# A change to a kernel

A Trainium2 kernel in Tile for eight cores. Each change is traced through the code before it is run; then its result is given, and at the end why.

## The inputs

From the reference program:

~~~python
kernel_name = 'mk_cond_seq_d4_seqx_r4_68aaa9'
~~~

The reference program's inputs, by name, type and shape, before any split over the cores:

~~~text
x: bfloat16 [16, 256, 256]
cond_256: bfloat16 [16, 64]
fside_BxS_0: bfloat16 [16, 256]
L0_cond_Wd: bfloat16 [128, 256]
L0_cond_bd: bfloat16 [128]
L0_cond_Wu: bfloat16 [256, 128]
L0_cond_bu: bfloat16 [256]
L0_cond_Wdd: bfloat16 [32768, 64]
L0_cond_bdd: bfloat16 [32768]
L0_cond_Wdu: bfloat16 [32768, 64]
L0_cond_bdu: bfloat16 [32768]
L1_cond_weight: bfloat16 [256]
L1_cond_bias: bfloat16 [256]
L1_cond_lin_w: bfloat16 [256, 64]
L1_cond_lin_b: bfloat16 [256]
L2_cond_W_t1: bfloat16 [256, 64]
L2_cond_b_t1: bfloat16 [256]
L2_cond_W_t2: bfloat16 [256, 256]
L2_cond_b_t2: bfloat16 [256]
L2_cond_W_c: bfloat16 [1536, 256]
L2_cond_b_c: bfloat16 [1536]
L2_cond_W_qkv: bfloat16 [768, 256]
L2_cond_b_qkv: bfloat16 [768]
L2_cond_W_o: bfloat16 [256, 256]
L2_cond_b_o: bfloat16 [256]
L2_cond_W_f1: bfloat16 [1024, 256]
L2_cond_b_f1: bfloat16 [1024]
L2_cond_W_f2: bfloat16 [256, 1024]
L2_cond_b_f2: bfloat16 [256]
L3_cond_norm_w: bfloat16 [256, 64]
L3_cond_up_w: bfloat16 [2048, 256]
L3_cond_down_w: bfloat16 [256, 1024]
~~~

## The kernel

This version passes the check below. Parts that the changes do not touch are left out, as marked.

~~~python
from concourse import mybir
import concourse.bass as bass
from concourse.masks import make_identity
BF = mybir.dt.bfloat16
F32 = mybir.dt.float32
F16 = mybir.dt.float16
I32 = mybir.dt.int32
U16 = mybir.dt.uint16
AF = mybir.ActivationFunctionType
OP = mybir.AluOpType
AX = mybir.AxisListType
SH = ("core_a", "core_b", "hbm")
GROUPS = [list(range(8))]
SHIFT = 44.0
def input_shard_spec():
    return {
        "x": (SH, None, None),
        "L0_cond_Wdd": (SH, None),
        "L0_cond_Wdu": (SH, None),
    }
def _n(ap):
    n = 1
    for d in ap.shape[1:]:
        n *= d
    return n
def _esize(ap):
    return 4 if ap.dtype in (F32, I32) else 2
class _Name:
    def __init__(self, name):
        self.name = name
class Bank:
    def __init__(self, rec, proto, pair):
        self.rec, self.pair, self.phys, self.left, self.end = rec, pair, None, 0, 0.0
        self.use = {}
        rec.count += 1
        self.tensor = _Name(f"ps_v{rec.count}")
        self.view = View(self, proto, ())
class View:
    def __init__(self, bank, proto, path):
        self.bank, self.proto, self.path = bank, proto, path
        self.tensor, self.shape, self.dtype = bank.tensor, proto.shape, proto.dtype
    def _then(self, f):
        return View(self.bank, f(self.proto), self.path + (f,))
    def __getitem__(self, k):
        return self._then(lambda a: a[k])
    def rearrange(self, p, **kw):
        return self._then(lambda a: a.rearrange(p, **kw))
    def bitcast(self, dt):
        return self._then(lambda a: a.bitcast(dt))
    def real(self):
        a = self.bank.phys
        for f in self.path:
            a = f(a)
        return a
class Rec:
    WAIT, COST = 0.11, 2
    PAD = 384
    HOP = 0.13
    def __init__(self, nc):
        self.nc = nc
        self.ops = []
        self.acc = {}
        self.free = {}
        self.now = 0.0
        self.direct = False
        self.cols = {2: 1536, 3: 2048}
        self.probe = None
        self.weight = 0.0
        self.count = 0
        self.singles = {}
# ... lines 71 to 78 left out
        self.tensor = _Eng(self, "tensor")
    def bank(self, proto, pair=False):
        b = Bank(self, proto, pair)
        self.pairs += pair
        return b.view
    def _place(self, b):
        if b.pair:
            c = [(max(self.singles[(i, 0)], self.singles[(i, 1)]), (i,)) for i in range(2) if (i, 0) in self.singles and (i, 1) in self.singles]
        else:
            c = [(t, k) for k, t in self.singles.items() if not (self.pairs and len(k) == 2)]
        return min(c, key=lambda e: (e[0], str(e[1])), default=None)
    def _take(self, b, k):
        b.at, b.phys = k, self.base[k]
        for j in [(k[0], 0), (k[0], 1)] if b.pair else [k]:
            del self.singles[j]
    def _drop(self, b):
        self.pairs -= b.pair
        for j in [(b.at[0], 0), (b.at[0], 1)] if b.pair else [b.at]:
            self.singles[j] = b.end
    def _span(self, ap):
        if isinstance(ap, View):
            return ap.tensor.name, 0, 4096
        row, sz = ap.ap[0][0], _esize(ap)
        if not isinstance(ap.offset, int):
            return ap.tensor.name, 0, 1 << 20
        lo = (ap.offset % row) if row else ap.offset
        hi = lo + sum(st * (n - 1) for st, n in ap.ap[1:]) + 1
        lo, hi = lo * sz, hi * sz
        if ap.tensor.name.startswith("ps_"):
            return ap.tensor.name, 0, 4096
        return ap.tensor.name, lo, hi
    def add(self, eng, dur, fn, reads, writes, after=()):
        if self.direct:
            return fn()
# ... lines 113 to 116 left out
        deps = {j for j in after if isinstance(j, int)}
        for ap, wr in [(a, False) for a in reads] + [(a, True) for a in writes]:
            name, lo, hi = self._span(ap)
            lst = self.acc.setdefault(name, [])
            keep = []
            for e in lst:
                l, h, j, w = e
                if l < hi and lo < h and (w or wr) and j != i:
                    deps.add(j)
                    if wr and lo <= l and h <= hi and j != i:
                        continue
                keep.append(e)
            keep.append((lo, hi, i, wr))
            self.acc[name] = keep
        self.ops.append(dict(e=eng, d=dur, fn=fn, deps=deps, w=self.weight, end=None, done=False))
        w = writes[0] if writes else None
        if w is not None and w.dtype == BF and w.shape[0] == 128 and 128 <= _n(w) <= 512 and not w.tensor.name.startswith("ps_"):
# ... lines 134 to 143 left out
    def pick(self, *calls):
        if self.direct:
            return calls[0]()
        i = calls[0]()
        o = self.ops[i]
        o["alt"] = [(o["e"], o["d"], o["fn"])]
        for c in calls[1:]:
            self.probe = []
            c()
            o["alt"].append(tuple(self.probe[0]))
            self.probe = None
        return i
    def arrive(self, ap, t):
        i = self.add("dma", 0.0, None, [], [ap])
        self.ops[i]["end"] = t
        self.ops[i]["done"] = True
    def _pe(self, t, cols, rows):
        w = int((t + 8.83) / 3.41333)
        self.cols[w] = self.cols.get(w, 0) + cols * rows
        d = cols * (0.000513 if self.cols.get(w - 1, 0) >= 3150 else 0.000833)
        return max(0.027, d * (0.5 if rows < 0.5 else 1.0))
    def _enough(self, t):
        return self.cols.get(int((t + 8.83) / 3.41333), 0) >= 6400
    def _spare(self, t):
        for k, free in self.singles.items():
            if free + self.HOP < t:
                src = max(((e, j) for e, j in self.recent if e + self.HOP <= t), default=(0.0, None))[1]
                src = self.zer[:] if src is None else self.srcs[src]
                n = _n(src)
                self.nc.tensor.matmul(self.base[k][:, 0:n], self.zer[:, 0:128], src, start=True, stop=True)
                self.singles[k] = t
                return n
        return 0
    def flush(self):
        ops = self.ops
# ... lines 179 to 192 left out
        while ready:
# ... lines 194 to 220 left out
            for b in o["banks"]:
                if b.phys is None:
                    self._take(b, self._place(b)[1])
                    if b.pair and self.PAD:
                        self.nc.tensor.matmul(b.phys[:, 0, 0:self.PAD], self.zer[:, 0:128], self.zer[:, 0:self.PAD], start=True, stop=True)
                        st += self._pe(st, self.PAD, 1.0)
            if o["e"] == "tensor":
# ... lines 228 to 233 left out
            o["end"] = st + o["d"]
            o["done"] = True
            self.free[o["e"]] = o["end"]
            o["fn"]()
# ... lines 238 to 250 left out
class _Eng:
    PE_COL = 0.00056
    def __init__(self, rec, name):
        self.rec, self.name = rec, name
    def __getattr__(self, op):
        def call(*args, after=(), **kw):
            real = getattr(getattr(self.rec.nc, self.name), op)
            isap = lambda a: type(a).__name__ in ("AP", "View")
            writes = [a for a in (args[0], kw.get("accum_out")) if isap(a)]
            reads = [a for a in args[1:] if isap(a)] + [v for k, v in kw.items() if isap(v) and k != "accum_out"]
            got = lambda a: a.real() if isinstance(a, View) else a
            return self.rec.add(self.name, self._dur(op, args, kw, writes, reads), lambda: real(*[got(a) for a in args], **{k: got(v) for k, v in kw.items()}), reads, writes, after)
        return call
    def _dur(self, op, args, kw, writes, reads):
# ... lines 265 to 287 left out
        if op == "tensor_tensor":
            if args[3:4] == (mybir.AluOpType.pow,):
                return 0.44 + 0.11 * n
            return max(0.1, n * 0.00245 if n < 1000 else n * 0.00196)
        return max(0.1, n * 0.00117)
def bc(ap, axis, n):
    shape = list(ap.shape)
    shape[axis] = n
    return ap.broadcast_to(shape)
def kernel(tc, ins, outs):
# ... lines 298 to 301 left out
    ) as PP:
        rec = Rec(nc)
        V, A, G, P = rec.vector, rec.scalar, rec.gpsimd, rec.tensor
        count = [0]
        def T(shape, dt=BF, name="t"):
            if rec.direct:
                n = 1
                for d in shape[1:]:
                    n *= d
                return W.tile(shape, dt, name=f"d_{n}_{dt}".replace(".", "_"), bufs=8 if n <= 8 else 2)
            count[0] += 1
            return C.tile(shape, dt, name=f"{name}_{count[0]}")
        big = [PP.tile([128, 2, 512], F32, name=f"ps_big{i}") for i in range(2)]
        one = [PP.tile([128, 512], F32, name=f"ps_one{i}") for i in range(4)]
# ... lines 316 to 324 left out
        def mm(dt=F32):
            if rec.direct:
                turn[0] += 1
                t = one[turn[0] % 4][:]
            else:
                t = rec.bank(one[0][:])
            return t if dt == F32 else t.bitcast(dt)
        def mm2():
            if rec.direct:
                turn[1] += 1
                return big[turn[1] % 2][:]
            return rec.bank(big[0][:], True)
        order = tc.manual_schedule()
        order.__enter__()
        zer = T([128, 512])
        nc.vector.memset(zer[:], 0.0)
        rec.zer = zer
        ident = T([128, 128], name="ident")
        make_identity(nc, ident[:])
        for i in range(7):
            nc.tensor.matmul(big[1][:, i % 2], zer[:, 0:128], zer[:], start=True, stop=True)
        warm = T([1, 2], F32)
        nc.vector.memset(warm[:], 0.0)
        r1 = lambda ap: ap.rearrange("(o n) -> o n", o=1)
        def load(eng, t, ap, at):
            eng.dma_start(t, ap)
            rec.arrive(t, at)
# ... lines 352 to 380 left out
        load(nc.gpsimd, rowa[:, 512:2048], r1(ins["L2_cond_b_c"]), 9.0)
        xt = T([128, 2, 2, 256])
        load(nc.sync, xt[:], ins["x"].rearrange("b (p t) d -> p b t d", p=128), 7.6)
        wdn = T([128, 256])
        bddn = T([128, 256])
# ... lines 386 to 400 left out
        at = 0
        for k, n, when in (("L0_cond_bu", 256, 9.4), ("L1_cond_lin_b", 256, 9.5), ("L2_cond_b_o", 256, 11.1),
                           ("L2_cond_b_f2", 256, 11.6)):
            ro[k] = at
            load(nc.gpsimd, rows[0:1, at:at + n], r1(ins[k]), when)
            at += n
            if k == "L1_cond_lin_b":
                load(nc.gpsimd, vec[0:6, :], ins["L2_cond_b_qkv"].rearrange("(n p) -> n p", p=128), 9.5)
                load(nc.gpsimd, vec[6:7, :], r1(ins["L0_cond_bd"]), 9.6)
                load(nc.gpsimd, vec[7:15, :], ins["L2_cond_b_f1"].rearrange("(n p) -> n p", p=128), 10.0)
                load(nc.gpsimd, lnw[:], bc(r1(ins["L1_cond_weight"]), 0, 128), 10.2)
                load(nc.gpsimd, lnb[:], bc(r1(ins["L1_cond_bias"]), 0, 128), 10.8)
        def row(k, a=0, n=256):
            return rows[:, ro[k] + a:ro[k] + a + n]
        rec.free.update(scalar=3.6, vector=0.3, gpsimd=9.6, tensor=3.4)
        def const(shape, dt, v, name="k"):
            t = T(shape, dt, name)
            V.memset(t[:], v)
            return t
        ones = const([128, 128], BF, 0.0)
        V.memset(ones[0:1, :], 1.0)
        onesb = const([128, 128], BF, 1.0)
        onef = const([128, 1], F32, 1.0)
        c256 = const([128, 1], BF, 1.0 / 256.0)
        shift = const([128, 1], F32, -SHIFT)
        mhalf = const([128, 2], F32, -0.5)
        snd = T([128, 8, 68], F32, name="snd")
        rcv = T([128, 8, 68], F32, name="rcv")
        sv = snd[:].bitcast(BF)[:, :, 0:128].rearrange("p s (w b k) -> p w s b k", w=2, b=2)
        V.memset(snd[64:128, :, 66:68], 0.0)
        par = T([128, 2], F32)
        idv = ident[:].rearrange("p (w two i) -> p two w i", two=2, i=16)
        for i in range(2):
            V.tensor_reduce(par[:, i:i + 1], idv[:, i], axis=AX.XY, op=OP.add)
        V.tensor_scalar(par[:], par[:], 0.25, None, OP.mult)
        identh = T([128, 128], F16)
        V.tensor_copy(identh[:], ident[:])
        def tr(out_, in_, idt=None):
            k = in_.shape[0]
            P.transpose(out_, in_, (idt or ident)[0:k, 0:k])
        condT = T([128, 16])
        p = mm(BF)
# ... lines 443 to 452 left out
        def hyperT(src, dst, vw, h, dve, b):
            p = b.bitcast(BF).rearrange("p (j c) -> p j c", j=8)
            for j in range(8):
                tr(p[:, j], src[:, h, j])
            o_ = dst.rearrange("p n d j -> p j n d")[:, h * 8:(h + 1) * 8]
            i_ = p.rearrange(vw, n=dst.shape[1])
            if dve:
                V.tensor_copy(o_, i_)
            else:
                A.activation(o_, i_, AF.Copy)
        def silu2(o, z):
            th = T([128, 32], F32)
            A.activation(th[:], z, AF.Tanh, scale=0.5)
            V.scalar_tensor_tensor(o, th[:], 1.0, z, OP.add, OP.mult)
        w3T = T([128, 3, 128])
        hyperT(wddn, wddT, "p j (n d) -> p j n d", 0, False, mm())
        p = mm(BF)
        tr(p[:, 0:128], w3[:, 1].rearrange("p t c -> p (t c)"))
        V.tensor_copy(w3T[:, 1], p[:, 0:128])
        hyperT(wddn, wddT, "p j (n d) -> p j n d", 1, True, mm())
        s1 = T([128, 2, 16])
        z = mm()
        P.matmul(z[:, 0:32], w3T[:, 1], condB[:].rearrange("p t b -> p (t b)"), start=True, stop=False)
        for t in range(2):
            P.matmul(z[:, t * 16:t * 16 + 16], tbuf[:, t * 128:(t + 1) * 128], ones[:, 0:16], start=False, stop=t == 1)
        silu2(s1[:].rearrange("p t b -> p (t b)"), z[:, 0:32])
        hyperT(wdun, wduT, "p j (n d) -> p j n d", 0, True, mm())
        wt2T = T([128, 2, 256])
        p = mm(BF)
# ... lines 482 to 487 left out
        for t in range(2):
            c = slice(t * 16, t * 16 + 16)
            for k in range(2):
                P.matmul(z2[:, c], wt2T[:, k, t * 128:(t + 1) * 128], s1[:, k], start=k == 0, stop=False)
            P.matmul(z2[:, c], fsn[:, t * 128:(t + 1) * 128], ident[:, 0:16], start=False, stop=False)
            P.matmul(z2[:, c], tbuf[:, 256 + t * 128:256 + (t + 1) * 128], ones[:, 0:16], start=False, stop=True)
        silu2(s2[:].rearrange("p t b -> p (t b)"), z2[:, 0:32])
        hyperT(wdun, wduT, "p j (n d) -> p j n d", 1, False, mm())
        hd = [mm(), mm()]
        for n in range(16):
            for t in range(2):
                c0 = ((n % 2) * 8 + n // 2) * 16
                P.matmul(hd[t][:, c0:c0 + 16], wddT[64 * t:64 * t + 64, n].rearrange("p d j -> p (d j)"),
                         condT[64 * t:64 * t + 64, :], start=True, stop=True, tile_position=(64 * t, 0))
        rec.weight = 30.0
        for t in range(2):
            V.tensor_scalar(sv[:, 0, :, :, 16 * t:16 * t + 16], hd[t][:, 0:256].rearrange("p (k s b) -> p s b k", s=8, b=2),
                            0.1, None, OP.mult)
        rec.weight = 0.0
        hu = mm()
        for dd in range(32):
            for t in range(2):
                P.matmul(hu[64 * t:64 * t + 64, dd * 16:dd * 16 + 16], wduT[64 * t:64 * t + 64, dd].rearrange("p d j -> p (d j)"),
                         condT[64 * t:64 * t + 64, :], start=True, stop=True, tile_position=(64 * t, 64 * t))
        rec.weight = 30.0
        A.activation(sv[:, 1], hu.rearrange("p (k s b) -> p s b k", s=8, b=2), AF.Copy, scale=0.1)
        rec.weight = 0.0
        wcT = T([128, 2, 256])
        p = mm(BF)
# ... lines 517 to 524 left out
        for i in range(2):
            for k in range(2):
                P.matmul(z[:, i * 16:i * 16 + 16], wcT[:, k, i * 128:i * 128 + 128], s2[:, k], start=k == 0, stop=False)
            P.matmul(z[:, i * 16:i * 16 + 16], bcc[:, i * 128:i * 128 + 128], ones[:, 0:16], start=False, stop=True)
        rec.weight = 30.0
        V.tensor_copy(snd[:, :, 64:66], z[:, 0:16].rearrange("p (s b) -> p s b", b=2))
        V.tensor_copy(snd[0:64, :, 66:68], z[0:64, 16:32].rearrange("p (s b) -> p s b", b=2))
        rec.weight = 0.0
        xT = T([128, 2, 2, 2, 128])
        for b in range(2):
            p = mm(BF)[:, 0:512].rearrange("p (t u c) -> p t u c", t=2, u=2)
            for tt in range(2):
                for t in range(2):
                    tr(p[:, t, tt], xt[:, b, tt, t::2])
            if b == 0:
                V.tensor_copy(xT[:, :, b], p)
            else:
                A.activation(xT[:, :, b], p, AF.Copy)
        bsd = T([128, 256])
        V.scalar_tensor_tensor(bsd[:], bddn[:], 0.1, wdn[:], OP.mult, OP.add)
        bsu = T([128, 2, 128])
        for t in range(2):
            V.scalar_tensor_tensor(bsu[:, t].rearrange("p (u n) -> p n u", u=2), bdun[:, t].rearrange("p (n u) -> p n u", u=2),
                                   0.1, wun[:, t].rearrange("p (n u) -> p n u", u=2), OP.mult, OP.add)
        bsdT = T([128, 2, 128])
        bsuT = T([128, 256])
        p = mm(BF)
        for t in range(2):
            tr(p[:, t * 128:(t + 1) * 128], bsd[:, t::2])
            tr(p[:, 256 + t * 128:256 + (t + 1) * 128], bsu[:, t])
        V.tensor_copy(bsdT[:].rearrange("p t (u n) -> p t n u", u=2), p[:, 0:256].rearrange("p (t n u) -> p t n u", t=2, u=2))
        A.activation(bsuT[:], p[:, 256:512], AF.Copy)
        vecs = T([128, 128])
        G.tensor_copy(vecs[:].rearrange("p (t i) -> p i t", t=2), vec[:].rearrange("p (i t) -> p i t", t=2))
        p = mm(BF)
        tr(p[:, 0:128], vec[:])
        tr(p[:, 128:256], vecs[:])
        vT = T([128, 15], F32)
        V.tensor_copy(vT[:], p[:, 0:15])
        bvT = T([128, 2])
        V.tensor_copy(bvT[:], p[:, 4:6])
        bdT = T([128, 1], F32)
        V.tensor_copy(bdT[:], p[:, 134:135])
        bq = T([128, 2, 2], F32)
        for i in range(2):
            V.tensor_scalar(bq[:, i], vT[:, 0:2], par[:, i:i + 1], None, OP.mult)
        p = mm(BF)
        for i, c in ((0, 0), (1, 2)):
            tr(p[:, i * 128:(i + 1) * 128], w3[:, c].rearrange("p t c -> p (t c)"))
        A.activation(w3T[:, 0::2], p[:, 0:256].rearrange("p (i d) -> p i d", i=2), AF.Copy)
        p = mm()
        for b in range(2):
            for t in range(2):
                P.matmul(p[:, b * 256 + t * 128:b * 256 + (t + 1) * 128], bc(cT[:, t, b:b + 1], 1, 128), w3T[:, 0], start=b + t == 0, stop=False)
        P.matmul(p, ones[:], bc(row("L1_cond_lin_b").unsqueeze(1), 1, 2), start=False, stop=True)
        tb = T([128, 2, 256])
        A.activation(tb[:].rearrange("p b d -> p (b d)"), p, AF.Tanh)
        sc3 = T([128, 2, 2], F32)
        p = mm()
        P.matmul(p[:, 0:4], w3T[:, 2], cT[:].rearrange("p t b -> p (t b)"), start=True, stop=True)
        V.tensor_scalar(sc3[:].rearrange("p t b -> p (t b)"), p[:, 0:4], 1.0, None, OP.add)
        w2 = T([128, 256])
        V.tensor_tensor(w2[:], lnw[:], lnw[:], OP.mult)
        rec.flush()
        sent = max(rec.ops[i]["end"] for lo, hi, i, w in rec.acc[snd.name if hasattr(snd, "name") else snd[:].tensor.name] if w)
        with tc.collective(replica_groups=GROUPS, shared_outs=[rcv[:]], sems=1) as cc:
            (s,) = cc.sems
            cc.remote_dma_broadcast_einops(rcv[:], snd[:], remote_sem=s, rearrange="R p S f -> S p R f")
            cc.wait_inc(s, 16, acquire=[rcv[:]])
        rv = rcv[:].bitcast(BF)[:, :, 0:128].rearrange("p r (w b k) -> p w b r k", w=2, b=2)
        got = sent + 1.75
        rec.arrive(rcv[:], got)
        rec.free["gpsimd"] = sent + 0.3
        def gcol(c, b):
            return rcv[:, c, 64 + b:65 + b]
        def wT(key, at):
            o_, i_ = ins[key].shape
            t = T([128, i_ // 128, o_], name="wT")
            nc.sync.dma_start_transpose(t[:], ins[key][:, :])
            rec.arrive(t[:], got + at)
            return t
        wqkvT = wT("L2_cond_W_qkv", 4.1)
        woT = wT("L2_cond_W_o", 4.9)
        wf1T = wT("L2_cond_W_f1", 7.4)
        wf2T = wT("L2_cond_W_f2", 9.4)
        wdT = wT("L3_cond_down_w", 11.5)
        wupT = wT("L3_cond_up_w", 15.4)
        lb2 = T([128, 256], F32)
        G.tensor_tensor(lb2[:], lnw[:], lnb[:], OP.mult)
        G.tensor_tensor(lb2[:], lb2[:], lnb[:], OP.add)
        cc1 = T([128, 2, 256])
        for b in range(2):
            tb2 = T([128, 256], F32)
            G.tensor_tensor(tb2[:], tb[:, b], lnw[:], OP.mult)
            G.tensor_tensor(cc1[:, b], tb2[:], lb2[:], OP.add)
        va = T([128, 2, 2, 16, 17])
        G.memset(va[:, 0], 1.0)
        G.memset(va[:, 1], 1.0)
        def rstd(var, n, eps, scale=None):
            v = T([128, n], F32)
            r = T([128, n], F32)
            if scale is None:
                V.tensor_scalar(v[:], var, eps, None, OP.add)
            else:
                V.tensor_scalar(v[:], var, scale, eps, OP.mult, OP.add)
            G.tensor_tensor(r[:], v[:], mhalf[:, 0:n], OP.pow)
            return r
        def stats(mv, src):
            st = T([128, 6], F32)
            V.bn_stats(st[:], src)
            V.bn_aggr(mv, st[:])
        wdb = T([128, 2, 2, 128])
        y = T([128, 2, 2, 256])
        hT = T([128, 2, 2, 2, 128])
        qm = T([128, 2, 2, 2, 256])
        kT = T([128, 2, 2, 256])
        def affine(o_, i_, sc, bi):
            rec.pick(lambda: V.tensor_scalar(o_, i_, bi, None, OP.add) if sc == 1.0 else V.tensor_scalar(o_, i_, sc, bi, OP.mult, OP.add),
                     lambda: A.activation(o_, i_, AF.Identity, bias=bi, scale=sc))
        def scaled(o_, i_, sc):
            rec.pick(lambda: V.tensor_scalar(o_, i_, sc, None, OP.mult), lambda: A.activation(o_, i_, AF.Copy, scale=sc))
        def copy(o_, i_):
            rec.pick(lambda: V.tensor_copy(o_, i_), lambda: A.activation(o_, i_, AF.Copy))
        def normT(src, mv, rs, g, dst, b):
            n = T([128, 2, 256])
            q = mm(BF)[:, 0:512].rearrange("p (k t c) -> p k t c", k=2, t=2)
            for tt in range(2):
                V.tensor_scalar(n[:, tt], src[:, tt], mv[:, tt, 0:1], rs[tt][:], OP.subtract, OP.mult)
                for k in range(2):
                    tr(q[:, k, tt], n[:, tt, k * 128:(k + 1) * 128])
            for k in range(2):
                affine(dst[:, k], q[:, k].rearrange("p t c -> p (t c)"), gcol(g + k, b), gcol(g + 2 + k, b))
            return n
        def lift(b):
            for t in range(2):
                V.tensor_tensor(wdb[:, b, t].rearrange("p (u r n) -> p u r n", u=2, r=8),
                                rv[:, 0, b, :, t * 16:(t + 1) * 16].rearrange("p r (u n) -> p u r n", u=2),
                                bsdT[:, t].rearrange("p (u r n) -> p u r n", u=2, r=8), OP.add)
            dn = mm()[:, 0:256]
            for t in range(2):
                P.matmul(dn, wdb[:, b, t], xT[:, t, b], start=t == 0, stop=t == 1)
            dnr = T([128, 256])
            rec.pick(lambda: A.activation(dnr[:], dn, AF.Relu, bias=bdT[:]),
                     lambda: V.tensor_scalar(dnr[:], dn, bdT[:], 0.0, OP.add, OP.max))
            x0 = mm().rearrange("p (t d) -> p t d", t=2)
            mv = T([128, 2, 2], F32)
            t1 = T([128, 2, 256], F32)
            for tt in range(2):
                P.matmul(x0[:, tt], dnr[:, tt * 128:(tt + 1) * 128], bsuT[:], start=tt == 0, stop=False)
                P.matmul(x0[:, tt], dnr[:, tt * 128:(tt + 1) * 128], rv[:, 1, b], start=False, stop=False)
            P.matmul(x0, ident[:], xt[:, b], start=False, stop=False)
            P.matmul(x0, ones[:], bc(row("L0_cond_bu").unsqueeze(1), 1, 2), start=False, stop=True)
            for tt in range(2):
                stats(mv[:, tt], x0[:, tt])
            r = rstd(mv[:, :, 1], 2, 1e-5)
            mv2 = T([128, 2, 2], F32)
            for tt in range(2):
                V.scalar_tensor_tensor(t1[:, tt], x0[:, tt], mv[:, tt, 0:1], w2[:], OP.subtract, OP.mult)
            rs = []
            for tt in range(2):
                V.scalar_tensor_tensor(y[:, b, tt], t1[:, tt], r[:, tt:tt + 1], cc1[:, b], OP.mult, OP.add)
                stats(mv2[:, tt], y[:, b, tt])
                rs.append(rstd(mv2[:, tt, 1:2], 1, 1e-5))
            return mv2, rs
        def qkv(b, mv2, rs):
            n = normT(y[:, b], mv2, rs, 0, hT[:, :, b].rearrange("p k t c -> p k (t c)"), b)
            p = mm()
            for k in range(2):
                for tt in range(2):
                    P.matmul(p[:, k:k + 1], n[:, tt, k * 128:(k + 1) * 128], c256[:], start=tt == 0, stop=tt == 1)
            hb = T([128, 2])
            for k in range(2):
                A.activation(hb[:, k:k + 1], p[:, k:k + 1], AF.Identity, bias=gcol(k + 2, b), scale=gcol(k, b))
            for j in range(2):
                for k in range(2):
                    P.matmul(p[:, 2 + j:3 + j], wqkvT[:, k, 256 + j * 128:384 + j * 128], hb[:, k:k + 1], start=k == 0, stop=k == 1)
            kb = T([128, 2], F32)
            V.tensor_scalar(kb[:], p[:, 2:4], -1.0, None, OP.mult)
            h = lambda k: hT[:, k, b].rearrange("p t c -> p (t c)")
            for j in (0, 2, 1, 3):
                q = mm()[:, 0:256]
                for k in range(2):
                    P.matmul(q, wqkvT[:, k, j * 128:(j + 1) * 128], h(k), start=k == 0, stop=k == 1)
                if j < 2:
                    for i in range(2):
                        affine(qm[:, b, i, j], q, par[:, i:i + 1], bq[:, i, j:j + 1])
                else:
                    affine(kT[:, b, j - 2], q, 1.0, kb[:, j - 2:j - 1])
            q = mm().rearrange("p (t d) -> p t d", t=2)
            for tt in range(2):
                for k in range(2):
                    P.matmul(q[:, tt], hT[:, k, b, tt], wqkvT[:, k, 512:768], start=k == 0, stop=k == 1)
            for tt in range(2):
                copy(va[:, b, tt, :, 0:16], q[:, tt].rearrange("p (h e) -> p h e", e=16))
        o_n = T([128, 2, 2, 256])
        rd = T([128, 2, 2, 2, 8, 1], F32)
        es = [T([128, 2, 2, 2, 128], name="e") for _ in range(5)]
        chunk = [0]
        lastexp = []
        nmT = T([128, 2, 128], name="nmT")
        nm = T([128, 128], name="nm")
        def negmax(b):
            for qt in range(2):
                V.memset(nm[:], 0.0)
                for half in range(2):
                    for wp in range(2):
                        s_ = mm2()
                        for i in range(2):
                            for w2_ in range(2):
                                w = wp * 2 + w2_
                                P.matmul(s_[:, w2_, i * 256:(i + 1) * 256], qm[32 * w:32 * w + 32, b, i, half, qt * 128:(qt + 1) * 128],
                                         kT[32 * w:32 * w + 32, b, half], start=True, stop=True, tile_position=(32 * w, 0))
                        V.tensor_reduce(nm[:].rearrange("q (w j) -> q w j", j=32)[:, wp * 2:wp * 2 + 2, half * 2:half * 2 + 2],
                                        s_.rearrange("p a (c k) -> p a c k", c=2), axis=AX.X, op=OP.max, negate=True)
                q = mm(BF)[:, 0:128]
                tr(q, nm[:])
                V.tensor_copy(nmT[:, qt], q)
        def attend(b, safe=False):
            for half in range(2):
                o = mm()[:, 0:272].rearrange("p (t h e) -> p t h e", t=2, h=8)
                for wp in range(2):
                    for i in range(2):
                        s_ = mm2()
                        e = es[chunk[0] % 5]
                        chunk[0] += 1
                        for kt in range(2):
                            for w2_ in range(2):
                                w = wp * 2 + w2_
                                dst = s_[:, w2_, kt * 256:(kt + 1) * 256]
                                P.matmul(dst, kT[32 * w:32 * w + 32, b, half, kt * 128:(kt + 1) * 128], qm[32 * w:32 * w + 32, b, i, half],
                                         start=True, stop=not safe, tile_position=(32 * w, 0))
                                if safe:
                                    c0 = 32 * w + half * 2 + i
                                    P.matmul(dst, bc(ident[32 * w:32 * w + 32, c0:c0 + 1], 1, 128),
                                             nmT[32 * w:32 * w + 32].rearrange("p a c -> p (a c)"),
                                             start=False, stop=True, tile_position=(32 * w, 0))
                        lastexp.append(A.activation(e[:].rearrange("p a b c d -> p (a b c d)"), s_.rearrange("p a b -> p (a b)"), AF.Exp,
                                                    bias=0.0 if safe else shift[:]))
                        for w2_ in range(2):
                            hh = (wp * 2 + w2_) * 2 + i
                            for qt in range(2):
                                for kt in range(2):
                                    P.matmul(o[:, qt, hh], e[:, w2_, kt, qt], va[:, b, kt, half * 8 + hh], start=kt == 0, stop=kt == 1)
                V.reciprocal(rd[:, b, half], o[:, :, :, 16:17])
                V.tensor_tensor(o_n[:, b, :, half * 128:(half + 1) * 128].rearrange("p t (h e) -> p t h e", e=16), o[:, :, :, 0:16],
                                bc(rd[:, b, half], 3, 16), OP.mult)
        wo = T([128, 2, 2, 256])
        wf2 = T([128, 2, 8, 256])
        rb = T([128, 2, 2, 256])
        abc = T([128, 2, 2, 256])
        def either(o_, a_, b_, op):
            rec.pick(lambda: V.tensor_tensor(o_, a_, b_, op), lambda: G.tensor_tensor(o_, a_, b_, op))
        def gates():
            ab = T([128, 8, 2])
            V.tensor_copy(ab[:], rcv[:, :, 66:68])
            for b in range(2):
                p = mm()
                for R in range(8):
                    P.matmul(p[:, R * 64:(R + 1) * 64], bc(ab[:, R, b:b + 1], 1, 128), ident[:, 0:64], start=True, stop=True)
                copy(abc[:, b].rearrange("p a d -> p (a d)"), p)
            p = mm()[0:1, 0:256]
            for k in range(2):
                P.matmul(p, bvT[:, k:k + 1], woT[:, k], start=k == 0, stop=k == 1)
            bo = T([128, 256], F32)
            G.memset(rb[:], 0.0)
            V.tensor_tensor(bo[0:1], p, row("L2_cond_b_o")[0:1], OP.add)
            for b in range(2):
                for k in range(2):
                    either(wo[:, b, k], woT[:, k], abc[:, b, 0], OP.mult)
                either(rb[0:1, b, 0], bo[0:1], abc[0:1, b, 0], OP.mult)
                either(rb[0:1, b, 1], row("L2_cond_b_f2")[0:1], abc[0:1, b, 1], OP.mult)
            for b in range(2):
                for k in range(8):
                    either(wf2[:, b, k], wf2T[:, k], abc[:, b, 1], OP.mult)
        tern = T([128, 8, 256], F16)
        mw = T([128, 1], F32)
        def ternary():
            wab = tbuf[:].rearrange("p (k d) -> p k d", k=8)
            V.tensor_scalar(wab.bitcast(U16), wdT[:].bitcast(U16), 0x7FFF, None, OP.bitwise_and)
            p = mm()[:, 0:256]
            for k in range(8):
                P.matmul(p, onesb[:], wab[:, k], start=k == 0, stop=k == 7)
            V.tensor_reduce(mw[:], p, axis=AX.X, op=OP.add)
            V.tensor_scalar(mw[:], mw[:], 1.0 / 262144.0, 1e-5, OP.mult, OP.max)
            iw = T([128, 1], F32)
            V.reciprocal(iw[:], mw[:])
            tn = tbuf[:].bitcast(F16).rearrange("p (k d) -> p k d", k=8)
            V.tensor_scalar(tern[:], wdT[:], iw[:], 0.5, OP.mult, OP.is_gt)
            V.tensor_scalar(tn, wdT[:], iw[:], -0.5, OP.mult, OP.is_lt)
            for k in range(8):
                either(tern[:, k], tern[:, k], tn[:, k], OP.subtract)
        x2 = T([128, 2, 2, 256])
        x3 = T([128, 2, 2, 256])
        ms = T([128, 2, 2], F32)
        yo = T([128, 2, 512])
        h2T = T([128, 2, 2, 256])
        gs = blk[0][:].rearrange("p (b j k t) -> p b j k t", b=2, j=2, k=4)
        hhs = blk[1][:].bitcast(F32).rearrange("p (t j f) -> p t j f", t=2, j=2)
        sqj = T([128, 256])
        ggs = [T([128, 512]) for _ in range(3)]
        qis = [T([128, 1024], F16) for _ in range(2)]
        qTs = [T([128, 8, 128], F16) for _ in range(2)]
        turns = [0]
        lastg = []
        def proj(b):
            q = mm(BF)[:, 0:512].rearrange("p (k t c) -> p k t c", k=2, t=2)
            for tt in range(2):
                for k in range(2):
                    tr(q[:, k, tt], o_n[:, b, tt, k * 128:(k + 1) * 128])
            oT = T([128, 2, 2, 128])
            copy(oT[:], q)
            p = mm().rearrange("p (t d) -> p t d", t=2)
            mv = T([128, 2, 2], F32)
            for tt in range(2):
                for k in range(2):
                    P.matmul(p[:, tt], oT[:, k, tt], wo[:, b, k], start=k == 0, stop=False)
                P.matmul(p[:, tt], ones[:], rb[:, b, 0], start=False, stop=True)
            rs = []
            for tt in range(2):
                V.tensor_tensor(x2[:, b, tt], p[:, tt], y[:, b, tt], OP.add)
                stats(mv[:, tt], x2[:, b, tt])
                rs.append(rstd(mv[:, tt, 1:2], 1, 1e-5))
            normT(x2[:, b], mv, rs, 4, h2T[:, b], b)
        def ffn(b):
            for jj in range(4):
                f1 = mm().rearrange("p (i t) -> p i t", i=2)
                for i in range(2):
                    c = (jj * 2 + i) * 128
                    for k in range(2):
                        P.matmul(f1[:, i], wf1T[:, k, c:c + 128], h2T[:, b, k], start=k == 0, stop=k == 1)
                for i in range(2):
                    j = jj * 2 + i
                    lastg.append(A.activation(gs[:, b, j // 4, j % 4], f1[:, i], AF.Gelu_apprx_tanh, bias=vT[:, 7 + j:8 + j], after=lastexp))
            if b == 1:
                A.activation(warm[:, 1:2], warm[:, 0:1], AF.Gelu, after=lastg)
            p = mm().rearrange("p (t d) -> p t d", t=2)
            for tt in range(2):
                for k in range(8):
                    P.matmul(p[:, tt], gs[:, b, k // 4, k % 4, tt * 128:(tt + 1) * 128], wf2[:, b, k], start=k == 0, stop=False)
                P.matmul(p[:, tt], ones[:], rb[:, b, 1], start=False, stop=True)
            for tt in range(2):
                V.tensor_tensor(x3[:, b, tt], p[:, tt], x2[:, b, tt], OP.add)
                A.activation(sqj[:], x3[:, b, tt], AF.Square, accum_out=ms[:, b, tt:tt + 1])
        def glu(b):
            r3 = rstd(ms[:, b], 2, 1e-6, 1.0 / 256.0)
            q = mm(BF)[:, 0:512].rearrange("p (k t c) -> p k t c", k=2, t=2)
            uT = T([128, 2, 2, 128])
            for tt in range(2):
                for k in range(2):
                    tr(q[:, k, tt], x3[:, b, tt, k * 128:(k + 1) * 128])
            for k in range(2):
                scaled(uT[:, k], q[:, k], sc3[:, k, b:b + 1])
            for tt in range(2):
                hh = hhs[:, tt]
                for j in range(2):
                    u = [mm(), mm()]
                    for gv in (1, 0):
                        for k in range(2):
                            c0 = gv * 1024 + j * 512
                            P.matmul(u[gv], uT[:, k, tt], wupT[:, k, c0:c0 + 512], start=k == 0, stop=k == 1)
                    gg = ggs[turns[0] % 3]
                    turns[0] += 1
                    A.activation(gg[:], u[1], AF.Gelu, scale=r3[:, tt:tt + 1], after=lastg)
                    V.scalar_tensor_tensor(hh[:, j], u[0], r3[:, tt:tt + 1], gg[:], OP.mult, OP.mult)
                am = T([128, 1], F32)
                hf = hh.rearrange("p a b -> p (a b)")
                V.tensor_reduce(am[:], hf, axis=AX.X, op=OP.max, apply_absolute_value=True)
                V.tensor_scalar(am[:], am[:], 1e-5, 1.0 / 127.0, OP.max, OP.mult)
                sq = T([128, 1], F32)
                V.reciprocal(sq[:], am[:])
                co = T([128, 1], F32)
                V.tensor_tensor(co[:], am[:], mw[:], OP.mult)
                qi = qis[tt]
                rec.pick(lambda: V.tensor_scalar(qi[:], hf, sq[:], 1536.0, OP.mult, OP.add),
                         lambda: A.activation(qi[:], hf, AF.Copy, scale=sq[:], bias=1536.0))
                q = mm(F16).rearrange("p (k c) -> p k c", k=8)
                for k in range(8):
                    tr(q[:, k], qi[:, k * 128:(k + 1) * 128], identh)
                qT = qTs[tt]
                rec.pick(lambda: A.activation(qT[:].rearrange("p k c -> p (k c)"), q.rearrange("p k c -> p (k c)"), AF.Copy, bias=-1536.0),
                         lambda: V.tensor_scalar(qT[:].rearrange("p k c -> p (k c)"), q.rearrange("p k c -> p (k c)"), -1536.0, None, OP.add))
                yp = mm()[:, 0:256]
                for k in range(8):
                    P.matmul(yp, qT[:, k], tern[:, k], start=k == 0, stop=k == 7)
                V.scalar_tensor_tensor(yo[:, b, tt * 256:(tt + 1) * 256], yp, co[:], x3[:, b, tt], OP.mult, OP.add)
                send(b, tt)
        fi = T([1, 1], I32)
        cnts = T([128, 8, 1], F32)
        def gather(dst, src, then=None):
            def go():
                with tc.collective(replica_groups=GROUPS, shared_outs=[dst], sems=1) as cc:
                    (s,) = cc.sems
                    cc.remote_dma_broadcast_einops(dst, src, remote_sem=s, repeat="R p f -> S p R f")
                    cc.wait_inc(s, 16, acquire=[dst])
                if then is not None:
                    then()
            rec.add("link", 1.6, go, [src], [dst])
        def flag():
            f = T([128, 2, 64], F32)
            cnt = T([128, 1], F32)
            rdf = rd[:].rearrange("p a b c d e -> p (a b c d e)")
            V.tensor_scalar(f[:, 0], rdf, 1e-30, None, OP.is_gt)
            V.scalar_tensor_tensor(f[:, 1], rdf, 1e30, f[:, 0], OP.is_lt, OP.mult, accum_out=cnt[:])
            gather(cnts[:], cnt[:])
        def verdict():
            p = mm()[0:1, 0:8]
            P.matmul(p, onef[:], cnts[:, :, 0], start=True, stop=True)
            most = T([1, 1], F32)
            V.tensor_reduce(most[:], p, axis=AX.X, op=OP.min)
            V.tensor_scalar(fi[:], most[:], 8192.0, None, OP.not_equal)
        ov = out.rearrange("(r b) (p t) d -> b t p r d", p=128, b=2)
        evs = [[T([128, 8, 256], name="ev") for _ in range(2)] for _ in range(2)]
        def send(b, tt):
            rec.weight = (3 - 2 * b - tt) * 3.0
            gather(evs[b][tt][:], yo[:, b, tt * 256:(tt + 1) * 256], lambda: nc.sync.dma_start(ov[b, tt], evs[b][tt][:]))
            rec.weight = 0.0
        up = [lift(b) for b in range(2)]
        gates()
        for b in range(2):
            qkv(b, *up[b])
        attend(0)
        attend(1)
        flag()
        proj(0)
        ternary()
        proj(1)
        ffn(0)
        ffn(1)
        glu(0)
        verdict()
        glu(1)
        rec.flush()
        order.__exit__(None, None, None)
        fl = nc.values_load(fi[0:1, 0:1], min_val=0, max_val=1)
        rec.direct = True
        with tc.If(fl != 0, preferred_fallthrough_block=False):
            for b in range(2):
                negmax(b)
                attend(b, True)
                proj(b)
                ffn(b)
            for b in range(2):
                glu(b)
~~~

## The check

Each version is built for the chip and then run in the instruction-level simulator with its race detector on. The run must end, and the outputs must be finite and agree with the reference within bounds. A version can fail by a data race, a semaphore race, a deadlock, NaN or inf, wrong values, a read of memory that it has not written, or a refusal by the build. The simulator fills memory that was never written with NaN and refuses most reads of bytes that still belong to an earlier tile. Tile gives a tile its slot at its first write; tiles of one tag take their slots in the order in which the code first writes them, while other ready work may be reordered; a deadlock over slots is found when the kernel is built.

## Change 1, to the kernel above

~~~diff
--- before.py
+++ after.py
@@ -621,13 +621,13 @@
         G.memset(va[:, 0], 1.0)
         G.memset(va[:, 1], 1.0)
         def rstd(var, n, eps, scale=None):
-            v = T([128, n], F32)
             r = T([128, n], F32)
             if scale is None:
-                V.tensor_scalar(v[:], var, eps, None, OP.add)
+                G.tensor_scalar(r[:], var, eps, -0.5, OP.add, OP.pow)
             else:
+                v = T([128, n], F32)
                 V.tensor_scalar(v[:], var, scale, eps, OP.mult, OP.add)
-            G.tensor_tensor(r[:], v[:], mhalf[:, 0:n], OP.pow)
+                G.tensor_scalar(r[:], v[:], -0.5, None, OP.pow)
             return r
         def stats(mv, src):
             st = T([128, 6], F32)
~~~

### Trace

1. The diff has one hunk, in `rstd`.
   - `v = T([128, n], F32)` moves into the `else` branch, so the `scale is None` branch has one tile fewer.
   - `V.tensor_scalar(v[:], var, eps, None, OP.add)` becomes `G.tensor_scalar(r[:], var, eps, -0.5, OP.add, OP.pow)`.
   - The shared `G.tensor_tensor(r[:], v[:], mhalf[:, 0:n], OP.pow)` becomes, in the `else` branch only, `G.tensor_scalar(r[:], v[:], -0.5, None, OP.pow)`.
   - `mhalf` loses its reader. No PSUM bank or explicit semaphore is named.

2. Memory of the new GpSimd input. The callers pass `mv[:, :, 1]` in `lift`, `mv2[:, tt, 1:2]` in `lift`, `mv[:, tt, 1:2]` in `proj`, and `ms[:, b]` in `glu`. All come from `T`, which takes SBUF pools. Could one be a PSUM view, which the Trainium skill's PSUM page forbids GpSimd? Views of type `View` come only from `mm` and `mm2`, and `stats` reads those on VectorE through `V.bn_stats(st[:], src)` and writes `mv` in SBUF. GpSimd therefore sees SBUF only.

3. Shapes. In `lift` the first call has n = 2: `var` is [128, 2] with a step of two floats (8 bytes), and `r` is [128, 2] dense. The later calls have n = 1: [128, 1] into [128, 1]. In `glu`, `ms[:, b]` is [128, 2], `v` is [128, 2] and `r` is [128, 2]. Every pair matches, all are fp32 and 4-byte aligned.

4. Values. Operand order is first scalar `eps` with `OP.add`, second scalar -0.5 with `OP.pow`: (var + eps)^-0.5. In `glu`, VectorE forms ms/256 + 1e-6 and GpSimd then raises that to -0.5. Is the base ever zero or reversed with the exponent? Variance and mean square are nonnegative and eps is positive; the old tensor form had v as base and `mhalf` as exponent, the same order that tensor-then-scalar gives. For variance 1 both give about 1.0. The second scalar `None` with one op has the form already used on VectorE, `V.tensor_scalar(par[:], par[:], 0.25, None, OP.mult)`.

5. Dependencies in the recorder. `_Eng` collects `reads` from `args[1:]` that are APs, so `var` is recorded, and `writes` is `args[0]`, `r`. For the first `lift` call, `bn_aggr` writes `mv[:, tt]` for tt = 0 and 1, bytes 0–8 and 8–16; `mv[:, :, 1]` spans bytes 4–16 and meets both. For tt = 0 of `mv2` the read is bytes 4–8, inside the write 0–8. So G follows both VectorE writes in the recorded order, and the `scalar_tensor_tensor` reading `r` is recorded as a reader. Semaphores come from Tile's own tracking of the real instructions, so V→G→V is waited on both edges. In the `else` branch, V writes `v`, G reads it: the same cross-engine edge.

6. GpSimd neighbours. Could a Pool instruction read partitions another Q7 core has just written? `r` is partition-wise and its input comes from VectorE, so no such pair is added.

7. Slots on the fallback path. With `rec.direct` true, `T` uses tags of `bufs=8` for n ≤ 8. Each `proj` formerly took four [128, 1] fp32 tiles for its two `rstd` calls and now takes two. `glu` takes the [128, 2] pair as before; `r` is now requested before `v`, but slots go at first write, and `v` is still written first. Shared n = 1 tiles (`am`, `sq`, `co`) rotate over a less crowded tag. The change adds no tile to the tag and leaves the order of first writes as it was, so no new cycle over slots appears. On the recorded path each `C.tile` has its own counted name, and one fewer tile per call in the `scale is None` branch shrinks space.

8. Schedule shifts. One VectorE step is gone and G durations change, so `pick` and bank placement may choose differently. Parts of `flush` and `_dur` are left out; the lines printed use durations for order and placement, while `deps` carries correctness and Tile adds the waits. Does an order change expose PSUM reuse? Banks reuse the real tiles in `self.base`, tracked as memory by Tile, so reuse is waited upon, except between two TensorE instructions, which get queue order only.

9. Legality of the instruction. Is `pow` in a GpSimd `tensor_scalar` with immediates accepted? The kernel already runs `OP.pow` on GpSimd in tensor-tensor form and uses two-op immediates on VectorE; the combination itself appears nowhere else in the printed code. The Trainium skill does not say whether it is refused. This remains the one residual doubt. `mhalf` left unread is a written tile with no reader and harms nothing.

10. Weighing. No certain fault was found. The riskiest access is GpSimd reading `mv[:, :, 1]` straight after VectorE's `bn_aggr`, closed by `V.bn_aggr(mv, st[:])` being recorded as a write that overlaps the read and by Tile's cross-engine wait. The forecast is a pass, with a build refusal of the GpSimd `pow` form as the main alternative.

Verdict before the run: it passes the check (chance of passing: 80 in 100).

### Result

The version was refused by the build.

~~~text
AssertionError: tensor_scalar on nc.gpsimd: op0=add and op1=pow must each be one of bypass, add, subtract, mult, max, min, is_equal, is_gt, is_ge, is_le, is_lt, the Pool engine's TENSOR_SCALAR op set (neuron-cc: NCC_IXCG966 "Instruction engine check failed (Pool)"; a bit-vector op pair is a Vector-engine-only form there, NCC_IBIR766). not_equal and the bit-vector ops run on nc.vector.tensor_scalar; divide, pow, mod and abs_max on neither engine's tensor_scalar
~~~

## Trying a fix

Step 9 left this open as a doubt. The message's op0=add and op1=pow are those of `G.tensor_scalar(r[:], var, eps, -0.5, OP.add, OP.pow)`: add is in the Pool engine's TENSOR_SCALAR set, pow is not. The change set it off by folding the power into that instruction. The same slip stands in the `else` branch, `G.tensor_scalar(r[:], v[:], -0.5, None, OP.pow)`, which `glu` reaches. The message also bars pow from VectorE's tensor_scalar, so another engine does not help. The repair has to supply the power through the tensor_tensor form that the passing kernel used, with `mhalf` as exponent, while the eps add stays on GpSimd, off VectorE and without `v`, as the change intended.

~~~diff
--- before.py
+++ after.py
@@ -624,9 +624,10 @@
             r = T([128, n], F32)
             if scale is None:
-                G.tensor_scalar(r[:], var, eps, -0.5, OP.add, OP.pow)
+                G.tensor_scalar(r[:], var, eps, None, OP.add)
+                G.tensor_tensor(r[:], r[:], mhalf[:, 0:n], OP.pow)
             else:
                 v = T([128, n], F32)
                 V.tensor_scalar(v[:], var, scale, eps, OP.mult, OP.add)
-                G.tensor_scalar(r[:], v[:], -0.5, None, OP.pow)
+                G.tensor_tensor(r[:], v[:], mhalf[:, 0:n], OP.pow)
             return r
         def stats(mv, src):
~~~

A pass is expected. The remaining GpSimd tensor_scalar uses only add, which the message lists, and both powers use the form that already built. The new in-place power on `r` matches the in-place add on `lb2`; each Q7 core reads back its own partitions, and no tile is added. The remaining risk is the changed order from `flush`, part of which is left out, but recorded dependencies and Tile's waits should cover it. Chance of passing: 90 in 100.

The patched version passed the check.

The run confirms that the check, its build included, accepts GpSimd `tensor_scalar` with `add` alone and the restored tensor_tensor powers; it was not run on a chip. Neither of the two restored powers was tested alone. The patch cures the fault. It gives up the fused add and power, and the `else` branch computes as before the change, while the `scale is None` branch keeps the add on GpSimd and needs no `v`.

## Why change 1 failed

The rule that decides the case comes from the message: an operator is allowed per instruction form and engine, and the Pool engine's `tensor_scalar` has no power. Before the change these lines were protected because the power was a GpSimd `tensor_tensor` with a tile of exponents, and only the scaling and the add of `eps` used `tensor_scalar`, on VectorE. The one-operator form in the `else` branch falls under the same list, but no run tested it alone.

On a chip. The build refuses this version, so no program exists and nothing reaches a chip.

The trace in hindsight. Step 9 asked the right question but let the doubt weigh little. It leaned on `OP.pow` in tensor-tensor form and on two-op immediates on VectorE; neither precedent is the form and engine that the change uses.

The printed code gave a warning: the original `rstd` reads a tile of constants, `mhalf = const([128, 2], F32, -0.5)`, where an immediate -0.5 would have been simpler. That hints that the scalar form was unavailable; it does not prove it.

Step 4 took `V.tensor_scalar(par[:], par[:], 0.25, None, OP.mult)` to cover the one-op form, but it shows only `mult` on VectorE. The patched version shows that the aim could be kept in part: the add could move to GpSimd, as long as the power stayed in its old form.

To carry over. When a change moves an operator into another instruction form or engine, check that operator against that exact form on that engine: by this message `tensor_scalar` refuses `pow` on GpSimd and on VectorE, although the kernel that passes uses `pow` in a GpSimd `tensor_tensor`.
